# A change to a kernel

A Trainium2 kernel in raw Bass. Each change is traced through the code before it is run; then its result is given, and at the end why.

## The inputs

From the reference program:

~~~python
kernel_name = 'mk_decoder_preln_d4_seqx_r8_66ca7a'
~~~

The reference program's inputs, by name, type and shape:

~~~text
x: float32 [1, 1024, 128]
ctx_1024: float32 [1, 6404, 128]
mask_SxS_bc0: bool [1024, 1024]
mask_BxSxS2_if1: int32 [1, 1024, 6404]
mask_BxS2_bk0: bool [1, 6404]
mask_BxS2_if0: int32 [1, 6404]
L0_attn_Wq: float32 [128, 128]
L0_attn_Wk: float32 [32, 128]
L0_attn_Wv: float32 [32, 128]
L0_attn_Wp: float32 [128, 128]
L0_attn_q_gain: float32 [16]
L0_xattn_Wq: float32 [128, 128]
L0_xattn_Wk: float32 [128, 128]
L0_xattn_Wv: float32 [128, 128]
L0_xattn_hist_W: float32 [128, 256]
L0_xattn_hist_b: float32 [256]
L0_xattn_hist_ln_g: float32 [256]
L0_xattn_hist_ln_b: float32 [256]
L0_xattn_ctx_W1: float32 [256, 64]
L0_xattn_ctx_b1: float32 [64]
L0_xattn_ctx_W2: float32 [64, 1]
L0_xattn_ctx_b2: float32 [1]
L0_xattn_kg_W1: float32 [256, 128]
L0_xattn_kg_b1: float32 [128]
L0_xattn_kg_ln_g: float32 [128]
L0_xattn_kg_ln_b: float32 [128]
L0_xattn_kg_W2: float32 [128, 144]
L0_xattn_kg_b2: float32 [144]
L0_xattn_proj_W: float32 [128, 128]
L0_xattn_proj_b: float32 [128]
L0_ffn_Wg: float32 [128, 8]
L0_ffn_W1: float32 [8, 128, 256]
L0_ffn_W2: float32 [8, 256, 128]
L1_attn_time_decay: float32 [128]
L1_attn_time_first: float32 [128]
L1_attn_time_mix_k: float32 [1, 1, 128]
L1_attn_time_mix_v: float32 [1, 1, 128]
L1_attn_time_mix_r: float32 [1, 1, 128]
L1_attn_W_key: float32 [128, 128]
L1_attn_W_value: float32 [128, 128]
L1_attn_W_receptance: float32 [128, 128]
L1_attn_W_output: float32 [128, 128]
L1_xattn_Wq: float32 [128, 128]
L1_xattn_Wk: float32 [128, 128]
L1_xattn_Wv: float32 [128, 128]
L1_xattn_Wo: float32 [128, 128]
L1_xattn_bo: float32 [128]
L1_ffn_W1: float32 [128, 512]
L1_ffn_b1: float32 [512]
L1_ffn_W2: float32 [512, 128]
L1_ffn_b2: float32 [128]
L2_attn_w_qkv: float32 [384, 128]
L2_attn_w_out: float32 [128, 128]
L2_attn_b_out: float32 [128]
L2_attn_proj: float32 [8, 16, 128]
L2_xattn_q_w: float32 [128, 128]
L2_xattn_q_b: float32 [128]
L2_xattn_kv_w: float32 [128, 256]
L2_xattn_kv_b: float32 [256]
L2_xattn_proj_w: float32 [128, 128]
L2_xattn_proj_b: float32 [128]
L2_ffn_gate_w: bfloat16 [32, 128]
L2_ffn_bias: float32 [32]
L2_ffn_W1: bfloat16 [32, 128, 64]
L2_ffn_W3: bfloat16 [32, 128, 64]
L2_ffn_W2: bfloat16 [32, 64, 128]
L2_ffn_sw1: bfloat16 [64, 128]
L2_ffn_sw3: bfloat16 [64, 128]
L2_ffn_sw2: bfloat16 [128, 64]
L3_attn_Wq: float32 [4, 128, 128]
L3_attn_Wk: float32 [4, 128, 128]
L3_attn_Wv: float32 [4, 128, 128]
L3_attn_Wg: float32 [4, 128, 128]
L3_attn_Wo: float32 [4, 128, 128]
L3_attn_W1: float32 [4, 128, 256]
L3_attn_W2: float32 [4, 256, 128]
L3_attn_ln_scale: float32 [128]
L3_attn_ln_bias: float32 [128]
L3_attn_gn_scale: float32 [4, 128]
L3_attn_gn_bias: float32 [4, 128]
L3_xattn_Wk: float32 [128, 128]
L3_xattn_bk: float32 [128]
L3_xattn_Wv: float32 [128, 128]
L3_xattn_bv: float32 [128]
L3_xattn_Wq: float32 [128, 128]
L3_xattn_bq: float32 [128]
L3_xattn_Woff: float32 [80, 128]
L3_xattn_boff: float32 [80]
L3_xattn_Wo: float32 [128, 128]
L3_xattn_bo: float32 [128]
L3_ffn_W1: float32 [8, 128, 512]
L3_ffn_b1: float32 [8, 512]
L3_ffn_W2: float32 [8, 512, 128]
L3_ffn_b2: float32 [8, 128]
~~~

## The kernel

This version passes the check below. Parts that the changes do not touch are left out, as marked.

~~~python
from contextlib import ExitStack
import concourse.bass as bass
from concourse import mybir
P = 128
T = 1024
NT = T // P
D = 128
H = 16
HD = D // H
S = 6404
KT = (S + P - 1) // P
SP = KT * P
BANK = 512
# ... lines 14 to 28 left out
    def step(self, ins):
        ins.then_inc(self.sem, 1)
        self.n += 1
        self.eng.wait_ge(self.sem, self.base + self.n)
# ... lines 33 to 58 left out
def bc(ap, shape):
    while ap.ndim < len(shape):
        ap = ap.unsqueeze(ap.ndim)
    return ap.to_broadcast(list(shape))
def mid(ap, n):
    return ap.unsqueeze(1).to_broadcast([ap.shape[0], n, ap.shape[1]])
# ... lines 65 to 139 left out
        both = s.sb("both", [P, NT, 2])
# ... lines 141 to 273 left out
def experts(k, E, F, w1, w2, func, gate=None, b1=None, b2=None):
    nc = k.nc
    FC = F // P
    with Stage(nc) as s:
        hid = s.sb("hid", [P, 2, FC, T])
# ... lines 279 to 284 left out
        def _(pe):
# ... lines 286 to 294 left out
            def down_product(e):
# ... lines 296 to 298 left out
                for t in range(NT):
# ... lines 300 to 302 left out
                    for c in range(FC):
                        last = nc.tensor.matmul(out, hid[:, e % 2, c, t * P:(t + 1) * P], w2(e, c),
# ... lines 305 to 313 left out
        def _(act):
            for n in range(E * FC):
# ... lines 316 to 320 left out
                nc.scalar.activation(hid[:, e % 2, c, :],
# ... lines 322 to 336 left out
def relu_ffn(k):
    dr = k.dram
    F = 512
    FC = F // P
# ... lines 341 to 355 left out
def choice_ffn(k):
    nc, dr = k.nc, k.dram
    E, F = 8, 256
    FC = F // P
# ... lines 360 to 534 left out
def linear_attention(k):
    nc, dr = k.nc, k.dram
    HH, HW = 8, 16
    with Stage(nc) as s:
        wrows = s.sb("wrows", [HW, 2 * HH, D])
        proj = s.sb("proj", [HW, HH, D])
# ... lines 541 to 544 left out
        normalise(k, loads=[(wrows[:], dr["L2_attn_w_qkv"][0:2 * D].rearrange("(h j) i -> j h i", j=HW)),
                 (vrows[:], dr["L2_attn_w_qkv"][2 * D:3 * D]),
                 (proj[:], dr["L2_attn_proj"].rearrange("h j f -> j h f")),
                 (same[:], dr["c_same32"]), (b_out[:], row(k, "L2_attn_b_out", D))])
        folded = s.sb("folded", [P, 2 * HH, D])
        with Stage(nc) as g:
# ... lines 551 to 554 left out
            def _(pe):
                for i in range(2 * HH):
                    last = nc.tensor.matmul(k.ps[:, i // 4, (i % 4) * P:(i % 4 + 1) * P], wrows[:, i, :],
                                            proj[:, i % HH, :], start=True, stop=True)
# ... lines 559 to 573 left out
        with Stage(nc) as g:
# ... lines 575 to 580 left out
            qk = g.sem("qk")
# ... lines 582 to 590 left out
            def _(pe):
                def both(h):
# ... lines 593 to 596 left out
                    last.then_inc(qk, 1)
# ... lines 598 to 628 left out
            def _(dve):
# ... lines 630 to 634 left out
                def negative(h):
                    dve.wait_ge(qk, h + 1)
# ... lines 637 to 677 left out
def routed_ffn(k):
    nc, dr = k.nc, k.dram
    E, F, TOP = 32, 64, 4
    PLACES = 2 * (2 * 256) * TOP // E
    PAIRS = E // 2
    with Stage(nc) as s:
# ... lines 684 to 688 left out
        with Stage(nc) as g:
            raw = g.sb("raw", [P, 3, E * F], BF16)
            before = g.sb("before", [P, P])
            bias = g.sb("bias", [P, E])
            normalise(k, loads=[(raw[:, 0, :].rearrange("p (e f) -> p e f", e=E), dr["L2_ffn_W1"].rearrange("e d f -> d e f")),
                     (raw[:, 1, :].rearrange("p (e f) -> p e f", e=E), dr["L2_ffn_W3"].rearrange("e d f -> d e f")),
                     (raw[:, 2, :].rearrange("p (e d) -> p e d", d=D), dr["L2_ffn_W2"].rearrange("(q b) i d -> (b i) q d", b=2)),
# ... lines 696 to 715 left out
            def _(pool):
                nc.gpsimd.tensor_copy(wa[:].rearrange("p e f -> p (e f)"), raw[:, 0, :]).then_inc(wide, 1)
                nc.gpsimd.tensor_copy(wb[:].rearrange("p e f -> p (e f)"), raw[:, 1, :]).then_inc(wide, 1)
                nc.gpsimd.tensor_copy(wc[:].rearrange("p e f -> p (e f)"), raw[:, 2, :]).then_inc(wide, 1)
# ... lines 720 to 769 left out
        with Stage(nc) as g:
            act_a = g.sb("act_a", [P, 2, T])
            hid = g.sb("hid", [P, 2, T])
# ... lines 773 to 776 left out
            silu = g.sem("silu")
# ... lines 778 to 783 left out
            def _(pe):
                def up_products(q):
                    m = P if q < PAIRS else F
                    if q >= 1:
                        pe.wait_ge(silu, q)
# ... lines 789 to 805 left out
                def down_product(q):
                    pe.wait_ge(hid_ready, q + 1)
                    for t in range(NT):
                        m = P if q < PAIRS else F
                        w = wc[:, q, :] if q < PAIRS else k.wT["L2_ffn_sw2"][:]
                        last = nc.tensor.matmul(k.ps[:, 6 + t // 4, (t % 4) * P:(t % 4 + 1) * P],
                                                hid[0:m, q % 2, t * P:(t + 1) * P], w, start=(q == 0 and t % 4 == 0), stop=(q == PAIRS),
# ... lines 813 to 820 left out
            def _(act):
                for q in range(PAIRS + 1):
# ... lines 823 to 826 left out
                    nc.scalar.activation(act_a[0:m, q % 2, :], flat[0][0:m], ACT.Silu).then_inc(silu, 1)
            @block.vector
            def _(dve):
                for q in range(PAIRS + 1):
                    m = P if q < PAIRS else F
                    dve.wait_ge(silu, q + 1)
# ... lines 833 to 835 left out
                    one = nc.vector.tensor_tensor(hid[0:m, q % 2, :], flat[1][0:m], act_a[0:m, q % 2, :], ALU.mult)
                    if q < PAIRS:
# ... lines 838 to 840 left out
                        one = nc.vector.tensor_tensor(hid[:, q % 2, :], flat[2], hid[:, q % 2, :], ALU.mult)
# ... lines 842 to 914 left out
def context_sides(k, ctxT, wk, wv, bk, bv):
    nc = k.nc
    groups = [range(a, min(a + 4, KT)) for a in range(0, KT, 4)]
    with Stage(nc) as s:
# ... lines 919 to 961 left out
        def _(dve):
            dve.wait_ge(ones_set, 1)
            for g, ts in enumerate(groups):
# ... lines 965 to 977 left out
                else:
                    both = bv.rearrange("p (h d) -> p h d", d=HD).unsqueeze(1).to_broadcast([P, len(ts), H, HD])
# ... lines 980 to 1065 left out
def cross(k, q, out, mask8=None, maskT=None):
    nc = k.nc
    half = pieces()
# ... lines 1069 to 1079 left out
    with Stage(nc) as s:
# ... lines 1081 to 1120 left out
        def _(sp):
            sp.dma_start(fold[:], k.dram["c_fold"]).then_inc(fold_loaded, 16)
            for p in range(PAIRS):
# ... lines 1124 to 1128 left out
                for a in range(2):
# ... lines 1130 to 1133 left out
                    if p < 2:
                        sp.dma_start(kturned[a * SLOT + ONE:a * SLOT + ONE + 1, par, :].rearrange("p (t n) -> p t n", n=P),
                                     k.ends_dram.unsqueeze(0)).then_inc(ends_loaded[par], 16)
# ... lines 1137 to 1335 left out
def masked_attention(k):
    nc, dr = k.nc, k.dram
    with Stage(nc) as s:
# ... lines 1339 to 1346 left out
        with Stage(nc) as g:
            raw = g.sb("raw", [P, 3, S], I32)
# ... lines 1349 to 1358 left out
            def _(sp):
                for t in range(NT):
                    if t >= 3:
                        sp.wait_ge(kept, t - 1)
                    sp.dma_start(raw[:, t % 3, :], dr["mask_BxSxS2_if1"][0, t * P:(t + 1) * P]).then_inc(loaded[t % 3], 16)
            @block.scalar
            def _(act):
                for t in range(NT):
# ... lines 1367 to 1369 left out
                    nc.scalar.activation(scrap[:], raw[:, t % 3, :], ACT.Abs, accum_out=seen[:, t:t + 1]).then_inc(summed, 1)
            @block.vector
            def _(dve):
                o = InOrder(dve, order)
                nc.vector.memset(mask8[:, :, S:SP], 0.0).then_inc(kept, 1)
                for t in range(NT):
# ... lines 1376 to 1378 left out
                    nc.vector.tensor_scalar(mask8[:, t, 0:S].bitcast(mybir.dt.uint8), raw[:, t % 3, :], 0.0, byte[:, t:t + 1],
# ... lines 1380 to 1786 left out
def ternary_attention(k):
# ... lines 1788 to 1792 left out
    with Stage(nc) as s:
# ... lines 1794 to 1851 left out
        with Stage(nc) as g:
# ... lines 1853 to 1857 left out
            t2 = g.sb("t2", [P, NT, H, HD // 2])
# ... lines 1859 to 1874 left out
            def _(dve):
# ... lines 1876 to 1893 left out
                for src, heads, at, fac in ((q[:], H, 0, var[:, :, 0:H]), (kk, KVH, D, var[:, :, H:H + KVH])):
# ... lines 1895 to 1897 left out
                    cos, sin = (table[:, a].unsqueeze(2).to_broadcast([P, NT, heads, half]) for a in range(2))
                    x1, x2 = src4[:, :, :, 0:half], src4[:, :, :, half:HD]
                    u1, u2 = t1[:, :, 0:heads], t2[:, :, 0:heads]
# ... lines 1901 to 1906 left out
                    o.step(nc.vector.tensor_tensor(dst4, dst4, fac.unsqueeze(3).to_broadcast([P, NT, heads, HD]), ALU.mult))
# ... lines 1908 to 1930 left out
def context_kernels(k, kern, beside):
    nc, dr = k.nc, k.dram
    C, F = 2 * D, 64
    n = "L0_xattn_"
    with Stage(nc) as s:
# ... lines 1936 to 2010 left out
        with Stage(nc) as g:
            ehT = g.sb("ehT", [P, 2, SP])
            hid = g.sb("hid", [F, 2, BANK])
# ... lines 2014 to 2029 left out
            def _(pe):
# ... lines 2031 to 2050 left out
                def narrow(i):
                    lo, hi = chunks[i]
                    pe.wait_ge(hid_ready, i + 1)
                    for t in range(lo // P, hi // P):
                        last = nc.tensor.matmul(k.ps[:, 7, t:t + 1], hid[:, i % 2, t * P - lo:(t + 1) * P - lo], w2[:], start=True, stop=True)
# ... lines 2056 to 2066 left out
            def _(act):
                for p in range(len(parts) + 2):
# ... lines 2069 to 2077 left out
                    for i in of_part(p - 1):
# ... lines 2079 to 2082 left out
                        nc.scalar.activation(hid[:, i % 2, 0:hi - lo], k.ps[0:F, 4 + i % 3, 0:hi - lo], ACT.Gelu, bias=b1[:, 0:1]).then_inc(hid_ready, 1)
# ... lines 2084 to 2199 left out
def convolved_attention(k):
    nc, dr = k.nc, k.dram
    n = "L0_xattn_"
    with Stage(nc) as s:
# ... lines 2204 to 2219 left out
        with Stage(nc) as g:
# ... lines 2221 to 2240 left out
            def _(dve):
                o = InOrder(dve, order)
                for i, (src, parts) in enumerate(((qT, qparts), (kT, kparts))):
                    dve.wait_ge(product, i + 1)
                    made = k.ps[:, 2 * i:2 * i + 2, :].rearrange("p a b -> p (a b)")
                    if i == 0:
                        nc.vector.memset(flat[:, 0:1], 0.0).then_inc(order, 1)
                        nc.vector.memset(flat[:, T + 1:WINDOWS * WINDOW + 2], 0.0).then_inc(order, 1)
                        nc.vector.tensor_scalar(flat[:, 1:T + 1], made, HD ** -0.5, None, ALU.mult).then_inc(order, 1)
# ... lines 2250 to 2254 left out
                    else:
                        o.step(nc.vector.tensor_copy(kT[:], made))
# ... lines 2257 to 2272 left out
        def load_stacks(sp):
            for i, (stack, wide, use) in enumerate(((qstack, QW, (0, 1, 2, 0, 1, 0)), (kstack, T, (0, 0, 0, 1, 1, 2)))):
                sp.wait_ge(stored[i], 16)
                for slot, part in enumerate(use):
                    for odd in range(2):
                        first = 64 * odd + slot * HD
                        sp.dma_start(stack[first:first + HD],
                                     k.parts_dram[i, part, :, 0:wide].rearrange("(h o d) t -> o d h t", o=2, d=HD)[odd]).then_inc(loaded, 16)
# ... lines 2281 to 2304 left out
def planes(k, qstack, kstack, v, kern, shifts, out, loaded):
# ... lines 2306 to 2309 left out
    with Stage(nc) as s:
# ... lines 2311 to 2367 left out
        def score_at(pe, u, i):
# ... lines 2369 to 2373 left out
            for odd in range(2):
                own = 64 * odd
                last = nc.tensor.matmul(k.ps[:, 4 + odd, :], qstack[own:own + ONE, 2 * g + pair, win * P:(win + 1) * P],
# ... lines 2377 to 2514 left out
        def _(dve):
# ... lines 2516 to 2550 left out
            nc.vector.memset(plane[:], 0.0).then_inc(cleared, 1)
            nc.vector.memset(keep[:], 0).then_inc(cleared, 1)
            nc.vector.memset(lose[:], 0).then_inc(cleared, 1)
            nc.vector.memset(k.ps[:, 7, :], 0.0).then_inc(cleared, 1)
            dve.wait_ge(cleared, 4)
            by_row = kern[:].rearrange("p (h a c) -> p h a c", a=3, c=3)
            for a in range(3):
                weight = by_row[:, :, a, :].unsqueeze(3).to_broadcast([P, H, 3, ROWS_IN])
                place = shifts[:, a, :].unsqueeze(1).unsqueeze(1).to_broadcast([P, H, 3, ROWS_IN])
                o.step(nc.vector.tensor_tensor(spread[:] if a else bands[:], weight, place, ALU.mult))
                if a:
                    last = nc.vector.tensor_tensor(bands[:], bands[:], spread[:], ALU.add)
                    if a == 1:
                        o.step(last)
            last.then_inc(bands_ready, 1)
            for i in range(4):
                keep_some(0, i)
            keep_some(1, 0)
            for u in range(U + 3):
                if u >= 3:
                    finish(u - 3)
                if u < U:
                    keep_mixed(u, 0)
                if u + 1 < U:
                    for i in range(1, 4):
                        keep_some(u + 1, i)
                if u < U:
                    keep_mixed(u, 1)
                    place_top(u)
                if u + 2 < U:
                    keep_some(u + 2, 0)
class Tally:
    def __init__(self):
        self.at = {}
    def add(self, *name):
        assert name not in self.at
        self.at[name] = len(self.at) + 1
    def __call__(self, *name):
        return self.at[name]
CHUNK = 4
CHUNKS_OF_T = NT // CHUNK
LAYERS, RH, RW, RF = 4, 8, 16, 256
HASHED, HASH_F = 8, 512
NEAR = 5
HN = H * NEAR
LINE = 4 * HD
def last_steps():
    out = [("chain", c) for c in range(CHUNKS_OF_T)] + [("post", t) for t in range(CHUNK)]
    for half in range(CHUNKS_OF_T):
        out.append(("prepare", half))
        for e in range(HASHED):
            out.append(("expert", (half, e)))
            if half == 0 and e % 2 == 1:
                out.append(("post", CHUNK + e // 2))
        out.append(("finish", half))
    return out
def last_tallies():
    by_pe, by_act, by_dve = Tally(), Tally(), Tally()
    for kind, n in last_steps():
        if kind == "chain":
            by_dve.add("var", n)
            by_act.add("dev", n)
            for i in range(LAYERS):
                for e in ("var1", "h1", "hT1", "rotq", "rotk", "rin", "qv", "qin", "state", "prod0", "prod1", "y0", "prod2", "y1", "prod3",
                          "y2", "yT0", "y3", "yT1", "var3", "h2", "hT2"):
# ... lines 2616 to 2622 stand in the diff
                by_dve.add(e, n)
            by_act.add("dev4", n)
            for e in ("hT3", "qpT", "qp", "off"):
                by_pe.add(e, n)
        elif kind == "prepare":
            for e in ("var5", "h5", "hT5", "bucket"):
                by_dve.add(e, n)
            by_act.add("dev5", n)
            by_pe.add("hT5", n)
        elif kind == "expert":
            half, e = n
            for c in range(HASH_F // P):
                by_pe.add("widen", half, e, c)
                by_act.add("relu", half, e, c)
            if e == 0:
                by_pe.add("bucketT", half)
            else:
                by_pe.add("narrow", half, e - 1)
                by_dve.add("gated", half, e - 1)
        elif kind == "finish":
            by_pe.add("narrow", n, HASHED - 1)
            by_dve.add("gated", n, HASHED - 1)
            by_dve.add("acc", n)
            by_pe.add("accT", n)
        else:
            for e in ("used", "shifted", "sampled", "sT"):
                by_dve.add(e, n)
            by_act.add("exp", n)
            for e in ("sT", "ao"):
                by_pe.add(e, n)
    return by_pe, by_act, by_dve
def last_layer(k, out):
    nc = k.nc
    with Stage(nc) as s:
        layers_and_samples(k)
        stored = s.sem("stored")
        block = s.block()
        @block.sync
        def _(sp):
            sp.dma_start(out[0].rearrange("(t p) d -> p t d", p=P), k.x[:]).then_inc(stored, 16)
            sp.wait_ge(stored, 16)
def layers_and_samples(k):
    nc, dr = k.nc, k.dram
    n = "L3_xattn_"
    full, rest = S // P, S % P
    W = CHUNK * P
    by_pe, by_act, by_dve = last_tallies()
    steps = last_steps()
    lines_of = k.table_dram.rearrange("r (h c) -> (r h) c", h=H)
    with Stage(nc) as s:
        table = s.sb("table", [P, 2, NT, 8])
        within = s.sb("within", [P, RH * P])
        powers_in = s.sb("powers_in", [P, 2 * RH])
        blocks = s.sb("blocks", [P, P + 1])
        grow = s.sb("grow", [P, P])
        head_of = s.sb("head_of", [P, RH])
        ln = s.sb("ln", [P, 2])
        raw = s.sb("raw", [P, LAYERS, 4, D])
        wo = s.sb("wo", [P, LAYERS, D])
        gn = s.sb("gn", [P, 2, LAYERS])
# ... lines 2683 to 2713 left out
        loads += [(raw[:, :, j, :], dr["L3_attn_W" + m].rearrange("l p d -> p l d")) for j, m in enumerate("qkvg")]
# ... lines 2715 to 2719 left out
        turn_c = s.sb("turn_c", [P, NT, RW])
        turn_s = s.sb("turn_s", [P, NT, 2, RW // 2])
# ... lines 2722 to 2726 left out
        hTc = s.sb("hTc", [P, W])
        stats = s.sb("stats", [P, CHUNK, 6])
        both = s.sb("both", [P, CHUNK, 2])
# ... lines 2730 to 2733 left out
        t2 = s.sb("t2", [P, CHUNK, 2 * D])
        rot = s.sb("rot", [P, CHUNK, 2 * D])
        rin = s.sb("rin", [P, CHUNK, D])
        vpar = s.sb("vpar", [P, CHUNK * 2 * D + 2 * RW])
        siluT = s.sb("siluT", [P, W])
# ... lines 2739 to 2741 left out
        qv = s.sb("qv", [P, 4, W])
        kvm = s.sb("kvm", [P, CHUNK, D])
        state = s.sb("state", [P, LAYERS, CHUNK + 1, D])
        prod = s.sb("prod", [P, CHUNK, RH * P])
        carried = s.sb("carried", [P, W])
# ... lines 2747 to 2750 left out
        hid = t1[:].rearrange("p t n -> p (t n)")
        qpT = s.sb("qpT", [P, W])
        qp = k.h
        room = t2[:].rearrange("p t n -> p (t n)")
        pos, a, b = (room[:, j * CHUNK * HN:(j + 1) * CHUNK * HN].rearrange("p (t m) -> p t m", t=CHUNK) for j in range(3))
        c_ = rot[:].rearrange("p t n -> p (t n)")[:, 0:CHUNK * HN].rearrange("p (t m) -> p t m", t=CHUNK)
        index = s.sb("index", [P, NT, HN], U32)
        frac = s.sb("frac", [P, 2, NT, HN])
        line = s.sb("line", [P, 4, HN, LINE])
        room = prod[:].rearrange("p t n -> p (t n)")
        near = room[:, 0:HN * 2 * HD].rearrange("p (m d) -> p m d", m=HN)
        far = room[:, HN * 2 * HD:2 * HN * 2 * HD].rearrange("p (m d) -> p m d", m=HN)
        weighted = room[:, 2 * HN * 2 * HD:HN * 5 * HD].rearrange("p (m d) -> p m d", m=HN)
        score = s.sb("score", [P, HN])
        top = s.sb("top", [P, H])
        attended = s.sb("attended", [P, D])
        attT = s.sb("attT", [P, P])
        hash_small = s.sb("hash_small", [P, 4, CHUNK])
        hidden = [[t1[:, 0:2].rearrange("p t n -> p (t n)"), t1[:, 2:4].rearrange("p t n -> p (t n)"),
                   t2[:, 0:2].rearrange("p t n -> p (t n)"), t2[:, 2:4].rearrange("p t n -> p (t n)")],
                  [rot[:, 0:2].rearrange("p t n -> p (t n)"), rot[:, 2:4].rearrange("p t n -> p (t n)"),
                   k.hT[:, 0:BANK], k.hT[:, BANK:T]]]
        bucket_wide, bucketT, mixed, gated_out = kvm, rawT, carried, siluT
        tensor_done = s.sem("tensor_done")
        scalar_done = s.sem("scalar_done")
        vector_done = s.sem("vector_done")
        counted = s.sem("counted")
        spread = s.sem("spread")
        order = s.sem("order")
        gathered = [s.sem(f"gathered{i}") for i in range(4)]
        block = s.block()
        def slot(c, j):
            return (CHUNK * c + j) % (CHUNK + 1)
        def pair(ap):
            return ap.rearrange("p (t n) -> p t n", n=P)
        @block.gpsimd
        def _(pool):
            for t in range(NT):
                if t % CHUNK == 0:
                    pool.wait_ge(vector_done, by_dve("index", t // CHUNK))
                if t >= 4:
                    pool.wait_ge(vector_done, by_dve("used", t - 4))
                for j in range(HN):
                    nc.gpsimd.indirect_dma_start(line[:, t % 4, j, :], None, lines_of,
                                                 bass.IndirectOffsetOnAxis(ap=index[:, t, j:j + 1], axis=0)).then_inc(gathered[t % 4], 16)
        @block.tensor
        def _(pe):
            def turn_tiles(bank, src):
                for j in range(CHUNK):
                    last = nc.tensor.transpose(k.ps[:, bank, j * P:(j + 1) * P], src[:, j, :], k.ident[:])
                return last
            def between(c, i, n, bank=5):
                if c == 0 or i >= LAYERS // 2:
                    for _ in range(n):
                        nc.tensor.matmul(k.ps[:, bank, :], k.ident16[:], idle[:], start=True, stop=True)
            def all_heads(j):
                both = vpar[:, 2 * j * D:2 * (j + 1) * D + 2 * RW].rearrange("p (a n) -> p a n", a=2)[:, :, 0:D]
                return both.rearrange("p a (g n) -> p g a n", n=2 * RW)[:, :, :, 0:RW]
            def chain(c):
                for i in range(LAYERS):
                    if (c, i) != (0, 0):
                        between(c, i, 12)
                    pe.wait_ge(vector_done, by_dve("h1", c, i))
                    turn_tiles(4, hb).then_inc(tensor_done, 1)
# ... lines 2815 to 2828 stand in the diff
                        for j in range(CHUNK):
# ... lines 2830 to 2836 stand in the diff
                    def scores(j):
                        for r in range(2):
                            rows = slice(64 * r, 64 * r + 64)
                            last = nc.tensor.matmul(k.ps[:, 2 * (j % 2) + r, :], kqT[rows, j * P:(j + 1) * P],
                                                    qv[rows, :, j * P:(j + 1) * P], start=True, stop=True)
                        last.then_inc(tensor_done, 1)
                    def weigh(j):
                        for a in range(2):
                            last = nc.tensor.matmul(k.ps[:, 4 + 2 * (j % 2), :], vpar[:, (2 * j + a) * D:(2 * j + a + 1) * D],
                                                    prod[:, j, :].rearrange("p (g a n) -> p g a n", a=2, n=P)[:, :, a, :],
                                                    start=(a == 0), stop=(a == 1))
                        last.then_inc(tensor_done, 1)
# ... lines 2849 to 2855 stand in the diff
                    scores(1)
                    pe.wait_ge(vector_done, by_dve("qin", c, i))
                    pe.wait_ge(vector_done, by_dve("state", c, i))
                    for j in range(CHUNK):
                        last = nc.tensor.matmul(k.ps[:, 7, j * P:(j + 1) * P], state[:, i, slot(c, j), :],
                                                kqT[:, W + j * P:W + (j + 1) * P], start=True, stop=True)
                    last.then_inc(tensor_done, 1)
                    pe.wait_ge(vector_done, by_dve("prod0", c, i))
                    scores(2)
                    weigh(0)
                    pe.wait_ge(vector_done, by_dve("prod1", c, i))
                    scores(3)
                    weigh(1)
                    pe.wait_ge(vector_done, by_dve("y0", c, i))
                    pe.wait_ge(vector_done, by_dve("prod2", c, i))
                    weigh(2)
                    pe.wait_ge(vector_done, by_dve("y1", c, i))
                    norm(0)
                    pe.wait_ge(vector_done, by_dve("prod3", c, i))
                    weigh(3)
                    between(c, i, 4, bank=0)
                    pe.wait_ge(vector_done, by_dve("y3", c, i))
                    norm(1)
                    between(c, i, 3, bank=0)
                    for j in range(CHUNK):
                        if j % 2 == 0:
                            pe.wait_ge(vector_done, by_dve(f"yT{j // 2}", c, i))
                        last = nc.tensor.matmul(k.ps[:, 1, j * P:(j + 1) * P], yT[:, j * P:(j + 1) * P], wo[:, i, :], start=True, stop=True)
                    last.then_inc(tensor_done, 1)
                    between(c, i, 12)
                    pe.wait_ge(vector_done, by_dve("h2", c, i))
                    turn_tiles(3, hb).then_inc(tensor_done, 1)
                    between(c, i, 2)
                    pe.wait_ge(vector_done, by_dve("hT2", c, i))
                    for m in range(2):
                        last = nc.tensor.matmul(k.ps[:, m, :], w1[:, i, m * P:(m + 1) * P], hTc[:], start=True, stop=True)
                    last.then_inc(tensor_done, 1)
                    between(c, i, 2)
                    pe.wait_ge(scalar_done, by_act("hid", c, i))
                    for j in range(CHUNK):
                        for m in range(2):
                            last = nc.tensor.matmul(k.ps[:, 2, j * P:(j + 1) * P], hid[:, m * W + j * P:m * W + (j + 1) * P], w2[:, i, m, :],
                                                    start=(m == 0), stop=(m == 1))
                    last.then_inc(tensor_done, 1)
                pe.wait_ge(vector_done, by_dve("h3", c))
                turn_tiles(3, hb).then_inc(tensor_done, 1)
                pe.wait_ge(vector_done, by_dve("hT3", c))
                nc.tensor.matmul(k.ps[:, 4, 0:W], k.wT[n + "Wq"][:], hTc[:], start=True, stop=True).then_inc(tensor_done, 1)
                for j in range(CHUNK):
                    last = nc.tensor.matmul(k.ps[:, 1, j * P:(j + 1) * P], hTc[:, j * P:(j + 1) * P], k.wT[n + "Wq"][:], start=True, stop=True)
                last.then_inc(tensor_done, 1)
                pe.wait_ge(vector_done, by_dve("qpT", c))
                for j in range(CHUNK):
                    last = nc.tensor.matmul(k.ps[:, 2, j * HN:(j + 1) * HN], qpT[:, j * P:(j + 1) * P], k.wT[n + "Woff"][:], start=True, stop=True)
                last.then_inc(tensor_done, 1)
            def post(t):
                pe.wait_ge(vector_done, by_dve("sampled", t))
                nc.tensor.transpose(k.ps[:, 5, 0:P], attended[:], k.ident[:]).then_inc(tensor_done, 1)
                pe.wait_ge(vector_done, by_dve("sT", t))
                nc.tensor.matmul(k.ps[:, 5, P:2 * P], attT[:], k.wT[n + "Wo"][:], start=True, stop=True).then_inc(tensor_done, 1)
            def down(half, e):
                if e >= 2:
                    pe.wait_ge(vector_done, by_dve("gated", half, e - 2))
                for c in range(HASH_F // P):
                    pe.wait_ge(scalar_done, by_act("relu", half, e, c))
                    last = nc.tensor.matmul(k.ps[:, 6 + e % 2, :], hw2[:, e, c, :], hidden[e % 2][c], start=(c == 0),
                                            stop=(c == HASH_F // P - 1))
                last.then_inc(tensor_done, 1)
            def prepare(half):
                pe.wait_ge(vector_done, by_dve("h5", half))
                turn_tiles(4, hb).then_inc(tensor_done, 1)
            def expert(half, e):
                if e == 0:
                    pe.wait_ge(vector_done, by_dve("hT5", half))
                for c in range(HASH_F // P):
                    if e:
                        pe.wait_ge(scalar_done, by_act("relu", half, e - 1, c))
                    nc.tensor.matmul(k.ps[:, c, :], hw1[:, e, c * P:(c + 1) * P], hTc[:], start=True, stop=True).then_inc(tensor_done, 1)
                if e == 0:
                    pe.wait_ge(vector_done, by_dve("bucket", half))
                    for j in range(CHUNK):
                        last = nc.tensor.matmul(k.ps[:, 4, j * P:(j + 1) * P], bucket_wide[:, j, :], k.ident[:], start=True, stop=True)
                    last.then_inc(tensor_done, 1)
                else:
                    down(half, e - 1)
            def finish(half):
                down(half, HASHED - 1)
                pe.wait_ge(vector_done, by_dve("acc", half))
                turn_tiles(4, mixed[:].rearrange("p (t n) -> p t n", n=P)).then_inc(tensor_done, 1)
            pe.wait_ge(counted, 1)
            nc.tensor.matmul(k.ps[:, 5, 0:1], k.ones[:], few[:, 0:1], start=True, stop=True).then_inc(spread, 1)
            for kind, m in steps:
                if kind == "chain":
                    chain(m)
                elif kind == "post":
                    post(m)
                elif kind == "prepare":
                    prepare(m)
                elif kind == "expert":
                    expert(*m)
                else:
                    finish(m)
        @block.scalar
        def _(act):
            def root(dst, src, at):
                act.wait_ge(vector_done, at)
                nc.scalar.activation(dst[:], src[:], ACT.Sqrt).then_inc(scalar_done, 1)
            def chain(c):
# ... lines 2964 to 2978 stand in the diff
                        half = slice(2 * P * two, 2 * P * (two + 1))
                        act.wait_ge(tensor_done, by_pe(f"norm{two}", c, i))
                        nc.scalar.activation(spread_T[:, half], k.ps[:, 5, half], ACT.Sqrt, bias=eps[:, 0:1],
                                             scale=1.0 / RW).then_inc(scalar_done, 1)
                    root(dev, var, by_dve("var3", c, i))
                    act.wait_ge(tensor_done, by_pe("up", c, i))
                    nc.scalar.activation(hid, k.ps[:, 0:2, :].rearrange("p b n -> p (b n)"), ACT.Gelu_apprx_tanh).then_inc(scalar_done, 1)
                root(dev, var, by_dve("var4", c))
            def post(t):
                act.wait_ge(vector_done, by_dve("shifted", t))
                nc.scalar.activation(score[:], score[:], ACT.Exp).then_inc(scalar_done, 1)
            def prepare(half):
                root(dev, var, by_dve("var5", half))
            def expert(half, e):
                for c in range(HASH_F // P):
                    act.wait_ge(tensor_done, by_pe("widen", half, e, c))
                    if e >= 2:
                        act.wait_ge(tensor_done, by_pe("narrow", half, e - 2))
                    nc.scalar.activation(hidden[e % 2][c], k.ps[:, c, :], ACT.Relu, bias=hb1[:, e, c:c + 1]).then_inc(scalar_done, 1)
            def finish(half):
                pass
            act.wait_ge(loaded, n_loads)
            for kind, m in steps:
                if kind == "chain":
                    chain(m)
                elif kind == "post":
                    post(m)
                elif kind == "prepare":
                    prepare(m)
                elif kind == "expert":
                    expert(*m)
                else:
                    finish(m)
        @block.vector
        def _(dve):
            o = InOrder(dve, order)
            def centre(src, dst, stats, both, var, dev, inv, at, width):
                for j in range(width):
                    o.step(nc.vector.bn_stats(stats[:, j, :], src[j]))
                    o.step(nc.vector.bn_aggr(both[:, j, :], stats[:, j, :]))
                nc.vector.tensor_scalar(var[:], both[:, :, 1], 1e-5, None, ALU.add).then_inc(vector_done, 1)
                dve.wait_ge(scalar_done, at)
                o.step(nc.vector.reciprocal(inv[:], dev[:]))
                for j in range(width - 1):
                    o.step(nc.vector.tensor_scalar(dst[:, j, :], src[j], both[:, j, 0:1], inv[:, j:j + 1], ALU.subtract, ALU.mult))
                j = width - 1
                return nc.vector.tensor_scalar(dst[:, j, :], src[j], both[:, j, 0:1], inv[:, j:j + 1], ALU.subtract, ALU.mult)
            def heads(ap):
                return ap.rearrange("p t (h d) -> p t h d", d=RW)
            def members(ap, odd):
                return ap.rearrange("p t (h f two) -> p t h f two", two=2, f=RW // 2)[:, :, :, :, odd]
            def grown(c, i, j):
                return nc.vector.scalar_tensor_tensor(out=state[:, i, slot(c, j + 1), :], in0=state[:, i, slot(c, j), :],
                                                      scalar=blocks[:, P:P + 1], in1=kvm[:, j, :], op0=ALU.mult, op1=ALU.add)
            def retention(c, i):
                mine = [X[:, j, :] for j in range(CHUNK)]
                centre(mine, hb, stats, both, var, dev, inv, by_act("dev1", c, i), CHUNK).then_inc(vector_done, 1)
# ... lines 3036 to 3042 stand in the diff
                half = [P, CHUNK, 2 * RH, RW // 2]
                for odd in range(2):
                    o.step(nc.vector.tensor_tensor(members(t2[:], odd), members(qk, 1 - odd),
                                                   turn_s[:, ts, odd, :].unsqueeze(2).to_broadcast(half), ALU.mult))
                nc.vector.tensor_tensor(rot[:, :, 0:D], t1[:, :, 0:D], t2[:, :, 0:D], ALU.add).then_inc(vector_done, 1)
                nc.vector.tensor_tensor(rot[:, :, D:2 * D], t1[:, :, D:2 * D], t2[:, :, D:2 * D], ALU.subtract).then_inc(vector_done, 1)
                dve.wait_ge(vector_done, by_dve("rotk", c, i))
                fall = powers_in[:, RH:2 * RH].unsqueeze(1).unsqueeze(3).to_broadcast([P, CHUNK, RH, RW])
                nc.vector.tensor_tensor(heads(rin[:]), heads(rot[:, :, D:2 * D]), fall, ALU.mult).then_inc(vector_done, 1)
                dve.wait_ge(tensor_done, by_pe("turns", c, i))
                shape = [P, 4, W]
                nc.vector.tensor_tensor(qv[:], k.ps[:, 4, :].unsqueeze(1).to_broadcast(shape), fourth[:].unsqueeze(2).to_broadcast(shape),
                                        ALU.mult).then_inc(vector_done, 1)
                nc.vector.tensor_tensor(pair(kqT[:, W:2 * W]), pair(k.ps[:, 4, :]), mid(grow[:], CHUNK), ALU.mult).then_inc(vector_done, 1)
                dve.wait_ge(tensor_done, by_pe("kv", c, i))
                o.step(nc.vector.tensor_tensor(kvm[:], pair(k.ps[:, 7, :]), mid(blocks[:, 0:P], CHUNK), ALU.mult))
                for j in range(CHUNK - 2):
                    o.step(grown(c, i, j))
                grown(c, i, CHUNK - 2).then_inc(vector_done, 1)
                dve.wait_ge(vector_done, by_dve("state", c, i))
                o.step(grown(c, i, CHUNK - 1))
                def product(j):
                    nc.vector.tensor_tensor(prod[:, j, :].rearrange("p (r n) -> p r n", r=2), k.ps[:, 2 * (j % 2):2 * (j % 2) + 2, :],
                                            within[:].rearrange("p (r n) -> p r n", r=2), ALU.mult).then_inc(vector_done, 1)
                def gathered_heads(j):
                    mine = slice(j * P, (j + 1) * P)
                    dve.wait_ge(tensor_done, by_pe(f"pv{j}", c, i))
                    for g in range(4):
                        rows = slice(32 * g, 32 * g + 32)
                        o.step(nc.vector.tensor_tensor(rawT[rows, mine], k.ps[rows, 4 + 2 * (j % 2), g * P:(g + 1) * P],
                                                       carried[rows, mine], ALU.add))
                    nc.vector.tensor_tensor(sq[:, mine], rawT[:, mine], rawT[:, mine], ALU.mult).then_inc(vector_done, 1)
                def scaled(two):
                    half = slice(2 * P * two, 2 * P * (two + 1))
                    dve.wait_ge(scalar_done, by_act("dev2b" if two else "dev2a", c, i))
                    o.step(nc.vector.reciprocal(spread_T[:, half], spread_T[:, half]))
                    o.step(nc.vector.scalar_tensor_tensor(out=rawT[:, half], in0=spread_T[:, half], scalar=gn[:, 0, i:i + 1],
                                                          in1=rawT[:, half], op0=ALU.mult, op1=ALU.mult))
                    nc.vector.scalar_tensor_tensor(out=yT[:, half], in0=rawT[:, half], scalar=gn[:, 1, i:i + 1],
                                                   in1=siluT[:, half], op0=ALU.add, op1=ALU.mult).then_inc(vector_done, 1)
                dve.wait_ge(tensor_done, by_pe("scores0", c, i))
                product(0)
                dve.wait_ge(tensor_done, by_pe("scores1", c, i))
                product(1)
                dve.wait_ge(tensor_done, by_pe("carried", c, i))
                o.step(nc.vector.tensor_copy(carried[:], k.ps[:, 7, :]))
                gathered_heads(0)
                dve.wait_ge(tensor_done, by_pe("scores2", c, i))
                product(2)
                gathered_heads(1)
                dve.wait_ge(tensor_done, by_pe("scores3", c, i))
                product(3)
                gathered_heads(2)
                dve.wait_ge(scalar_done, by_act("silu", c, i))
                scaled(0)
                gathered_heads(3)
                scaled(1)
                dve.wait_ge(tensor_done, by_pe("wo", c, i))
                o.step(nc.vector.tensor_tensor(X[:], X[:], pair(k.ps[:, 1, :]), ALU.add))
                centre(mine, hb, stats, both, var, dev, inv, by_act("dev3", c, i), CHUNK).then_inc(vector_done, 1)
                dve.wait_ge(tensor_done, by_pe("hT2", c, i))
                nc.vector.tensor_scalar(hTc[:], k.ps[:, 3, 0:W], ln[:, 0:1], ln[:, 1:2], ALU.mult, ALU.add).then_inc(vector_done, 1)
                dve.wait_ge(tensor_done, by_pe("down", c, i))
                o.step(nc.vector.tensor_tensor(X[:], X[:], pair(k.ps[:, 2, :]), ALU.add))
            def chain(c):
                ts = slice(CHUNK * c, CHUNK * c + CHUNK)
                outer = [k.x[:, CHUNK * c + j, :] for j in range(CHUNK)]
                o.step(centre(outer, X, stats, both, var, dev, inv, by_act("dev", c), CHUNK))
# ... lines 3111 to 3113 left out
                centre(outer, hb, stats, both, var, dev, inv, by_act("dev4", c), CHUNK).then_inc(vector_done, 1)
                dve.wait_ge(tensor_done, by_pe("hT3", c))
                nc.vector.tensor_copy(hTc[:], k.ps[:, 3, 0:W]).then_inc(vector_done, 1)
# ... lines 3117 to 3140 left out
            def post(t):
# ... lines 3142 to 3148 left out
                q = qp[:, t, :].rearrange("p (h d) -> p h d", h=H).unsqueeze(2).to_broadcast([P, H, NEAR, HD])
# ... lines 3150 to 3155 left out
                dve.wait_ge(scalar_done, by_act("exp", t))
# ... lines 3157 to 3169 left out
            def prepare(half):
                mine = [k.x[:, CHUNK * half + j, :] for j in range(CHUNK)]
                centre(mine, hb, stats, both, var, dev, inv, by_act("dev5", half), CHUNK).then_inc(vector_done, 1)
                dve.wait_ge(tensor_done, by_pe("hT5", half))
                nc.vector.tensor_copy(hTc[:], k.ps[:, 4, :]).then_inc(vector_done, 1)
# ... lines 3175 to 3186 left out
            def expert(half, e):
                if e == 0:
                    dve.wait_ge(tensor_done, by_pe("bucketT", half))
                    o.step(nc.vector.tensor_copy(bucketT[:], k.ps[:, 4, :]))
                    o.step(nc.vector.tensor_scalar(qv[:, 1, :], bucketT[:], float(HASHED - 1), None, ALU.is_equal))
                else:
                    gated(half, e - 1)
            def gated(half, e):
                o.step(nc.vector.tensor_scalar(qv[:, e % 2, :], bucketT[:], float(e), None, ALU.is_equal))
                o.step(nc.vector.tensor_tensor(yT[:], qv[:, 0, :], qv[:, 1, :], ALU.add))
# ... lines 3197 to 3213 left out
            o.step(nc.vector.memset(state[:], 0.0))
# ... lines 3215 to 3220 left out
            by_head_v = raw[:, :, 2, :].rearrange("p l (h d) -> p l h d", d=RW)
            o.step(nc.vector.tensor_reduce(mean_v[:].rearrange("p (l h) -> p l h", l=LAYERS), by_head_v, AX.X, ALU.add))
            o.step(nc.vector.tensor_scalar(mean_v[:], mean_v[:], 1.0 / RW, None, ALU.mult))
            o.step(nc.vector.tensor_tensor(by_head_v, by_head_v,
                                           bc(mean_v[:].rearrange("p (l h) -> p l h", l=LAYERS), [P, LAYERS, RH, RW]), ALU.subtract))
            by_two = turn_c[:].rearrange("p t (f two) -> p t f two", two=2)
            o.step(nc.vector.tensor_copy(by_two, bc(table[:, 0], [P, NT, RW // 2, 2])))
            o.step(nc.vector.tensor_scalar(turn_s[:, :, 0, :], table[:, 1], -1.0, None, ALU.mult))
            o.step(nc.vector.tensor_copy(turn_s[:, :, 1, :], table[:, 1]))
# ... lines 3230 to 3329 left out
        k.ps = k.ctx.enter_context(nc.psum_tensor("ps", [P, NBANK, BANK], F32))
# ... lines 3331 to 3357 left out
        both = np.stack([np.cos(ang), np.sin(ang)]).astype(f)
# ... lines 3359 to 3394 left out
~~~

## The check

Each version is built for the chip and then run in the instruction-level simulator with its race detector on. The run must end, and the outputs must be finite and agree with the reference within bounds. A version can fail by a data race, a semaphore race, a deadlock, NaN or inf, wrong values, a read of memory that it has not written, or a refusal by the build. The simulator fills memory that was never written with NaN and refuses most reads of bytes that still belong to an earlier tile.

## Change 1, to the kernel above

~~~diff
--- before.py
+++ after.py
@@ -2616,7 +2616,7 @@
                     by_dve.add(e, n, i)
                 for e in ("dev1", "even", "odd", "silu", "kq", "dev2a", "dev2b", "dev3", "hid"):
                     by_act.add(e, n, i)
-                for e in ("hT1", "proj", "v", "g", "turns", "kv", "scores0", "scores1", "carried", "scores2", "pv0", "scores3", "pv1", "pv2", "norm0", "pv3",
+                for e in ("hT1", "proj", "g", "turns", "kv", "scores0", "scores1", "carried", "scores2", "pv0", "scores3", "pv1", "pv2", "norm0", "pv3",
                           "norm1", "wo", "hT2", "up", "down"):
                     by_pe.add(e, n, i)
             for e in ("var4", "h3", "hT3", "qpT", "index"):
@@ -2815,14 +2815,10 @@
                     between(c, i, 2)
                     pe.wait_ge(vector_done, by_dve("hT1", c, i))
                     for j in range(CHUNK):
-                        last = nc.tensor.matmul(k.ps[:, j // 2, 2 * P * (j % 2):2 * P * (j % 2 + 1)], hTc[:, j * P:(j + 1) * P],
-                                                raw[:, i, 0:2, :].rearrange("p m d -> p (m d)"), start=True, stop=True)
+                        last = nc.tensor.matmul(k.ps[:, j, 0:3 * D], hTc[:, j * P:(j + 1) * P],
+                                                raw[:, i, 0:3, :].rearrange("p m d -> p (m d)"), start=True, stop=True)
                     last.then_inc(tensor_done, 1)
-                    for j in range(CHUNK):
-                        last = nc.tensor.matmul(k.ps[:, 2, j * P:(j + 1) * P], hTc[:, j * P:(j + 1) * P], raw[:, i, 2, :],
-                                                start=True, stop=True)
-                    last.then_inc(tensor_done, 1)
-                    nc.tensor.matmul(k.ps[:, 3, :], raw[:, i, 3, :], hTc[:], start=True, stop=True).then_inc(tensor_done, 1)
+                    nc.tensor.matmul(k.ps[:, 7, :], raw[:, i, 3, :], hTc[:], start=True, stop=True).then_inc(tensor_done, 1)
                     between(c, i, 2)
                     for m, bank, made in ((0, 4, "rotq"), (1, 6, "rotk")):
                         pe.wait_ge(vector_done, by_dve(made, c, i))
@@ -2830,7 +2826,7 @@
                             last = nc.tensor.transpose(k.ps[:, bank, j * P:(j + 1) * P], rot[:, j, m * D:(m + 1) * D], k.ident[:])
                     last.then_inc(tensor_done, 1)
                     pe.wait_ge(vector_done, by_dve("rin", c, i))
-                    pe.wait_ge(scalar_done, by_act("odd", c, i))
+                    pe.wait_ge(scalar_done, by_act("silu", c, i))
                     for j in range(CHUNK):
                         last = nc.tensor.matmul(k.ps[:, 7, j * P:(j + 1) * P], rin[:, j, :], all_heads(j), start=True, stop=True)
                     last.then_inc(tensor_done, 1)
@@ -2849,7 +2845,6 @@
                     def norm(two):
                         nc.tensor.matmul(k.ps[:, 5, 2 * P * two:2 * P * (two + 1)], blocks[:, 0:P], sq[:, 2 * P * two:2 * P * (two + 1)],
                                          start=True, stop=True).then_inc(tensor_done, 1)
-                    pe.wait_ge(scalar_done, by_act("silu", c, i))
                     pe.wait_ge(scalar_done, by_act("kq", c, i))
                     pe.wait_ge(vector_done, by_dve("qv", c, i))
                     scores(0)
@@ -2964,15 +2959,15 @@
                 root(dev, var, by_dve("var", c))
                 for i in range(LAYERS):
                     root(dev, var, by_dve("var1", c, i))
-                    act.wait_ge(tensor_done, by_pe("v", c, i))
-                    made = k.ps[:, 2, :].rearrange("p (t g a d) -> p t g a d", g=4, a=2, d=RW)
+                    act.wait_ge(tensor_done, by_pe("proj", c, i))
+                    made = k.ps[:, 0:CHUNK, 2 * D:3 * D].rearrange("p t (g a d) -> p t g a d", g=4, a=2, d=RW)
                     kept = vpar[:, 0:2 * W].rearrange("p (t a g n) -> p t a g n", a=2, g=4, n=2 * RW)
                     for a in range(2):
                         for j in range(CHUNK):
                             last = nc.scalar.copy(kept[:, j, a, :, a * RW:(a + 1) * RW], made[:, j, :, a, :])
                         last.then_inc(scalar_done, 1)
                     act.wait_ge(tensor_done, by_pe("g", c, i))
-                    nc.scalar.activation(siluT[:], k.ps[:, 3, :], ACT.Silu).then_inc(scalar_done, 1)
+                    nc.scalar.activation(siluT[:], k.ps[:, 7, :], ACT.Silu).then_inc(scalar_done, 1)
                     act.wait_ge(tensor_done, by_pe("turns", c, i))
                     nc.scalar.copy(kqT[:, 0:W], k.ps[:, 6, :]).then_inc(scalar_done, 1)
                     for two in range(2):
@@ -3036,7 +3031,7 @@
                 dve.wait_ge(tensor_done, by_pe("hT1", c, i))
                 nc.vector.tensor_scalar(hTc[:], k.ps[:, 4, 0:W], ln[:, 0:1], ln[:, 1:2], ALU.mult, ALU.add).then_inc(vector_done, 1)
                 dve.wait_ge(tensor_done, by_pe("proj", c, i))
-                qk = k.ps[:, 0:2, :].rearrange("p b (t n) -> p (b t) n", t=2)
+                qk = k.ps[:, 0:CHUNK, 0:2 * D]
                 ts = slice(CHUNK * c, CHUNK * c + CHUNK)
                 shape = [P, CHUNK, 2 * RH, RW]
                 o.step(nc.vector.tensor_tensor(heads(t1[:]), heads(qk), turn_c[:, ts, :].unsqueeze(2).to_broadcast(shape), ALU.mult))
~~~

### Trace

1. Hunks in order.
- Tally: `"v"` leaves the `by_pe` list; all later `tensor_done` counts drop by one per layer.
- PE projection: q, k, v become one matmul per j into `k.ps[:, j, 0:3 * D]` (banks 0 to 3, columns 0:384), moving operand `raw[:, i, 0:3, :]`. The v loop and its increment go. The gate matmul moves from bank 3 to bank 7.
- PE wait before the kv matmuls into bank 7: `"odd"` becomes `"silu"`.
- PE wait on `"silu"` before `scores(0)` is removed.
- ScalarE: waits on `"proj"` instead of `"v"`; `made` reads banks 0 to 3, columns 256:384; Silu reads bank 7.
- VectorE: `qk` reads banks 0 to 3, columns 0:256.

2. Counts. PE increments per layer now run hT1, proj, g, turns, kv, and on as before; the tally lists the same order. One name and one `then_inc` were removed together. For c=0, i=0: hT1=1, proj=2, g=3, turns=4, kv=5. No printed line still asks for `by_pe("v", ...)`. The ScalarE tally for c=0, i=0 is dev=1, dev1=2, even=3, odd=4, silu=5, kq=6, unchanged.

3. Shapes and legality. `raw` is `[P, LAYERS, 4, D]`; `raw[:, i, 0:3, :]` is contiguous, so `(m d)` merges to 384 columns. The output is 384 fp32 = 1536 bytes, inside one 2 KiB bank, with `start=True, stop=True`. `raw[:, :, 2, :]` is centred in place by VectorE (`by_head_v`) in the preamble; the first projection waits on `by_dve("hT1", 0, 0)`, which comes after those `o.step` calls. `made` is `[P, 4, 128]` split as g=4, a=2, d=16, which gives 128; t now steps one bank. `qk` is `[P, 4, 256]`; `heads` gives 16 heads of 16, matching `[P, CHUNK, 2 * RH, RW]`, with q in 0:128 and k in 128:256 as before. All columns read were written by the projection.

4. Are banks 0 to 3 free when the projection writes them? Bank 3 was last read by VectorE at `hT2` or `hT3`, bank 2 by the X add after `"down"`, bank 1 after `"wo"`. All precede `h1` and `hT1` of the next layer in VectorE's program, and PE waits on `by_dve("hT1", c, i)`. ScalarE's Gelu read of banks 0:2 signals `"hid"`, which PE waited on in the layer before. For c=1, i=0 the reads of `qp` and `off` in banks 1 and 2 lie in lines left out, but the old code wrote those same banks at this point behind the same wait on `hT1`.

5. Is bank 7 free for the gate matmul? Its last reader is `o.step(nc.vector.tensor_copy(carried[:], k.ps[:, 7, :]))` of the previous layer. `step` waits for completion, and `hT1` of the next layer is incremented after it; PE waits on that. Both chains run before any `down`, so the expert use of banks 6 and 7 comes later in `steps`.

6. Gate, Silu, kv in bank 7. ScalarE waits on `"g"` (3), reads bank 7, increments to 5. PE waits `scalar_done >= 5` before the kv matmuls overwrite bank 7. The count 5 needs all five increments, those of `"even"` and `"odd"` included, so `vpar` is covered at least as far as it was with 4. Cycle? Silu needs only `"g"`, issued before that wait. The next ScalarE wait is `"turns"`, also issued before. No deadlock arises here.

7. The removed `"silu"` wait. It guarded bank 3 against `scores(1)` (banks 2 and 3 for j=1). Bank 3 now holds projection data for j=3. `scores(0)` and `scores(1)` write banks 0 to 3 after `pe.wait_ge(scalar_done, by_act("kq", c, i))` (6) and `by_dve("qv", c, i)`. These follow the ScalarE copies and the VectorE reads of `qk`, so the overwrite is ordered after both readers.

8. Two readers of banks 0 to 3. ScalarE: `act.wait_ge(tensor_done, by_pe("proj", c, i))`, then eight `nc.scalar.copy` reading `made[:, j, :, a, :]`: a=0 banks 0, 1, 2, 3, then a=1 banks 0, 1, 2, 3, all 128 partitions. VectorE: `dve.wait_ge(tensor_done, by_pe("proj", c, i))`, then the `tensor_tensor` on `heads(qk)` and two on `members(qk, 1 - odd)`, each sweeping banks 0 to 3 on all partitions. Both are released by the same value, `tensor_done >= 2` for c=0, i=0. In the old code the two were apart: VectorE read banks 0 and 1, ScalarE bank 2.

9. Does any wait order them? ScalarE's last wait on `vector_done` before the copies is `"var1"` in `root`, long before the `qk` reads. VectorE's last wait on `scalar_done` before them is `"dev1"` (2) in `centre`; its next is in `scaled` and on `"silu"`, far after. PE waits on `"rotq"` and `"silu"` only order later PE work. So the copies and the three `tensor_tensor` reads are unordered, in every one of the eight (c, i) trips, the last (c=1, i=3) the same as the first.

10. Do disjoint columns or read-only access excuse it? ScalarE reads columns 256:384 and VectorE 0:256, and neither writes PSUM. The Trainium skill, "PSUM — Partial Sum Buffer", states that any two different engines on one bank and 32-partition quadrant at once raise a collision, ScalarE read against VectorE read included, whether they touch the same bytes or disjoint columns, and that the guard must be by bank, not by address. Here all four quadrants of four banks are shared. This is raw Bass, so only the written semaphores keep engines apart, and step 9 found none.

11. Remaining places. The warm-up matmuls of `between` go to bank 5 or bank 0; the bank 0 ones follow `weigh(3)` and the wait on `"prod3"`, untouched by the diff. The transposes into banks 4 and 6 keep their waits on `"rotq"` and `"rotk"`. `siluT` is still read after `dve.wait_ge(scalar_done, by_act("silu", c, i))`. No SBUF or PSUM space is added. Values, if the reads are sound, equal the old ones: the same products, laid out differently.

12. Weighing. Counts, shapes, bank 7 reuse and the removed wait all close on printed lines. The one open fault is the unordered ScalarE and VectorE reads of PSUM banks 0 to 3 after `"proj"`, present on every schedule from c=0, i=0 of the last layer. The check counts a PSUM bank conflict as a data race. The residual doubt is whether the detector flags two readers at disjoint columns; if it goes only by bytes written, the version would pass with right values. The forecast is a data race by bank conflict.

Verdict before the run: it fails with a data race (chance of passing: 22 in 100).

### Result

The version failed with a data race.

~~~text
PsumBankConflict: PSUM bank conflict (core 0): Activation READ(ps) and the earlier DVE READ(ps) both use PSUM bank 0, partitions 0-31, and nothing orders them: the earlier instruction is DVE instruction #6711 and engine Activation is only synchronized with DVE instructions through #6710.
Prior Instruction I-55829 : DVE TensorTensor wait:S[tensor_done_1]>=2 out=[dt.float32@t1_2_set:[[1024, 128], [1, 1024]]] in=[dt.float32@ps_set:[[4096, 128], [512, 4], [1, 256]], dt.float32@turn_c_1_set:[[128, 128], [16, 4], [0, 16], [1, 16]]] op=AluOpType.mult  update:S[order_31]++1
Current Instruction I-55353 : ACT TensorCopy wait:S[tensor_done_1]>=2 out=[dt.float32@vpar_1_set:[[1056, 128], [32, 4], [1, 16]]] in=[dt.float32@ps_set+256:[[4096, 128], [32, 4], [1, 16]]] 
~~~

## Trying a fix

Steps 8 to 10 found this fault. DVE #6711, the `t1` multiply, and the ACT copy at `ps+256` both wait only for `tensor_done_1>=2`. The copies must follow all three `qk` reads; `"rotq"` is the first existing `vector_done` count after their `o.step` waits.

~~~diff
--- before.py
+++ after.py
@@ -2961,4 +2961,5 @@
                     root(dev, var, by_dve("var1", c, i))
                     act.wait_ge(tensor_done, by_pe("proj", c, i))
+                    act.wait_ge(vector_done, by_dve("rotq", c, i))
                     made = k.ps[:, 0:CHUNK, 2 * D:3 * D].rearrange("p t (g a d) -> p t g a d", g=4, a=2, d=RW)
                     kept = vpar[:, 0:2 * W].rearrange("p (t a g n) -> p t a g n", a=2, g=4, n=2 * RW)
~~~

All three VectorE reads of banks 0 to 3 complete before `"rotq"` is counted, so every ScalarE copy follows them. `"rotq"` needs nothing from these copies or from Silu, so no cycle forms, and no count or space changes. Bank 7 and the overwrite by `scores(0)` stay ordered through `"silu"`, `"kq"` and `"qv"`. The remaining risk is a second conflict hidden behind the first, in left-out lines; a pass is likely. Chance of passing: 90 in 100.

The patched version passed the check.

The run confirms that the `"rotq"` wait clears the reported conflict with counts and banks unchanged; the patched version was not run on a chip. It cures the fault. The copies also wait for the SBUF add into `rot[:, :, 0:D]`, and Silu behind them waits too, though it reads bank 7, so its overlap with the `qk` reads is given up. VectorE could instead wait for `"odd"` before its first `qk` read, so the try's "must follow" is too strong: either order of the two readers removes the conflict.

## Why change 1 failed

The rule is in the Trainium skill, "PSUM — Partial Sum Buffer", and the message agrees: two engines may not use one bank and quadrant at once, even as readers of disjoint columns. Before the change, VectorE read `qk` from banks 0 and 1 and the ScalarE copies read bank 2, so these reads needed no order between them.

By that page a chip would be harmed when the reads overlap: a collision error and mostly wrong data for the readers; not run on a chip.

The trace in hindsight. Steps 8, 9 and 10 hold and decide the case. The run settles the doubt of step 12: the detector does flag two readers at disjoint columns of one bank. Step 4 rested, for c=1, i=0, on left-out reads of banks 1 and 2 and on the old code's behaviour; step 3 assumed that the `by_head_v` preamble precedes the chains, whose call is left out. The patched version keeps both unchanged, and it passed.

To carry over. When a raw Bass change merges matmul outputs so that ScalarE and VectorE read from the same PSUM bank in the same 32-partition quadrant, check that a semaphore orders one reader after the other. A shared wait on the producer, disjoint columns and read-only access do not keep them apart.
